# A change to a kernel

A Trainium2 kernel in raw Bass. Each change is traced through the code before it is run; then its result is given, and at the end why.

## The inputs

From the reference program:

~~~python
kernel_name = 'mk_lm_tower_d1_tok_ids1024_r4_ac8eb6'
~~~

The reference program's inputs, by name, type and shape:

~~~text
x: int32 [2, 2048]
L0_tok_emb: float32 [8000, 256]
L0_tok_wq: float32 [256, 256]
L0_tok_bq: float32 [256]
L0_tok_wk: float32 [256, 256]
L0_tok_bk: float32 [256]
L0_tok_wv: float32 [256, 256]
L0_tok_bv: float32 [256]
L0_tok_wo: float32 [256, 256]
L0_tok_bo: float32 [256]
L0_attn_f_in_w: float32 [1024, 256]
L0_attn_f_conv_w: float32 [512, 4]
L0_attn_f_conv_b: float32 [512]
L0_attn_f_xproj_w: float32 [48, 512]
L0_attn_f_dt_w: float32 [512, 16]
L0_attn_f_dt_b: float32 [512]
L0_attn_f_A_log: float32 [512, 16]
L0_attn_f_D: float32 [512]
L0_attn_f_out_w: float32 [256, 512]
L0_attn_b_in_w: float32 [1024, 256]
L0_attn_b_conv_w: float32 [512, 4]
L0_attn_b_conv_b: float32 [512]
L0_attn_b_xproj_w: float32 [48, 512]
L0_attn_b_dt_w: float32 [512, 16]
L0_attn_b_dt_b: float32 [512]
L0_attn_b_A_log: float32 [512, 16]
L0_attn_b_D: float32 [512]
L0_attn_b_out_w: float32 [256, 512]
L0_ffn_U1: float32 [256, 64]
L0_ffn_V1: float32 [64, 1024]
L0_ffn_b1: float32 [1024]
L0_ffn_U2: float32 [1024, 64]
L0_ffn_V2: float32 [64, 256]
L0_ffn_b2: float32 [256]
~~~

## The kernel

This version passes the check below. Parts that the changes do not touch are left out, as marked.

~~~python
import concourse.bass as bass
from concourse import mybir
from contextlib import ExitStack, contextmanager
import numpy as np
FP32 = mybir.dt.float32
BF16 = mybir.dt.bfloat16
I32 = mybir.dt.int32
U32 = mybir.dt.uint32
ALU = mybir.AluOpType
ACT = mybir.ActivationFunctionType
AX = mybir.AxisListType
P = 128
B, S, D = 2, 2048, 256
T = B * S
VOCAB = 8000
H, DK = 16, 16
HG = 4
G = B * H // HG
PARTS = 3
# ... lines 20 to 23 left out
CH = 512
NC = S // CH
NT = S // P
KD = D // P
VW = 32
LN_EPS = 1e-5
DI, DS, DC, R = 512, 16, 4, 16
ND = DI // P
# ... lines 32 to 37 left out
def semaphores(nc):
    taken = []
    def sem(name, start=ONE):
        taken.append(nc.alloc_semaphore(name=name))
        if start:
            nc.sync.sem_inc(taken[-1], start)
        return taken[-1]
    yield sem
    nc.clear_and_free_semaphores(taken)
# ... lines 47 to 52 left out
def embed_and_project(nc, sem, x, emb, weights, biases, q_scr, k_scr, v_all):
    with ExitStack() as ctx:
        def sb(name, shape, dt):
            return ctx.enter_context(nc.sbuf_tensor(name, shape, dt))
        def pb(name, shape, dt):
            return ctx.enter_context(nc.psum_tensor(name, shape, dt))
        ident = sb("p_ident", [P, P], FP32)
# ... lines 60 to 71 left out
        parts = [sb(f"p_parts{n}", [P, 2, PARTS, KD, CH], BF16) for n in "qk"]
# ... lines 73 to 76 left out
        w_in = sem("w_in")
# ... lines 78 to 94 left out
        with nc.Block() as block:
            @block.sync
            def _(sp):
                sp.dma_start(ids_i[:, :], x.rearrange("b (n p) -> (b n) p", p=P)).then_inc(ids_in, 16)
                for w, src in zip(w_sb, weights):
                    sp.dma_start(w[:, :, :], src.rearrange("(k p) n -> p k n", p=P)).then_inc(w_in, 16)
                for bc, src in zip(b_col, biases):
                    sp.dma_start(bc[:, :], src.rearrange("(k p) -> p k", p=P),
                                 allow_slow_non_contiguous=True).then_inc(w_in, 16)
                sp.dma_start(bv_row[:, :], biases[2].partition_broadcast(P)).then_inc(w_in, 16)
                for b, c, n, buf in chunks(sp):
                    for a, scr in enumerate((q_scr, k_scr)):
                        sp.wait_ge(parts_ok[a], ONE + n + 1)
                        for i in range(PARTS):
                            dst = scr[i, bass.ds(b, 1), :, bass.ds(c * CH, CH)].rearrange("b (k p) s -> p (b k) s", p=P)
                            sp.dma_start(dst, parts[a][:, buf, i]).then_inc(stored[a][buf], 16)
# ... lines 111 to 127 left out
            def _(pe):
                pe.wait_ge(ident_ok, ONE + 1)
                pe.wait_ge(ids_step, ONE + 4)
                nc.tensor.transpose(ps_t[:, 0, 0:NI], ids_f[:, 3], ident[0:NI, 0:NI]).then_inc(ids_col, 1)
                pe.wait_ge(ids_ok, ONE + 1)
                pe.wait_ge(w_in, ONE + 96)
# ... lines 134 to 160 left out
            def _(act):
                act.wait_ge(w_in, ONE + 96)
                for b, c, n, buf in chunks(act):
                    act.wait_ge(ht_ps, ONE + n + 1)
                    nc.scalar.activation(hT[:, buf], ps_t[:, :, :], ACT.Copy).then_inc(ht_ok, 1)
                    for a in range(2):
                        act.wait_ge(mm_done[a], ONE + n + 1)
                        act.wait_ge(parts_ok[a], ONE + n)
                        for m in range(KD):
                            nc.scalar.activation(full[a][:, m], ps_qk[a][:, m], ACT.Identity,
                                                 bias=b_col[a][:, m:m + 1]).then_inc(full_ok[a], 1)
            @block.vector
            def _(dve):
# ... lines 174 to 176 left out
                nc.vector.tensor_scalar(ids_f[:, 1], ids_f[:, 0], 0.0, float(VOCAB), ALU.is_lt, ALU.mult).then_inc(ids_step, 1)
                dve.wait_ge(ids_step, ONE + 2)
                nc.vector.tensor_tensor(ids_f[:, 2], ids_f[:, 0], ids_f[:, 1], ALU.add).then_inc(ids_step, 1)
# ... lines 180 to 183 left out
                dve.wait_ge(w_in, ONE + 96)
                for b, c, n, buf in chunks(dve):
                    for a in range(2):
                        dve.wait_ge(full_ok[a], ONE + KD * n + KD)
                        dve.wait_ge(stored[a][buf], ONE + (n - buf) * 8 * PARTS)
                        part = [parts[a][:, buf, i] for i in range(PARTS)]
                        done = (n * 2 + a) * 3
                        nc.vector.tensor_copy(part[0], full[a][:, :, :]).then_inc(step, 1)
                        dve.wait_ge(step, ONE + done + 1)
                        nc.vector.tensor_tensor(rest[:, :, :], full[a][:, :, :], part[0], ALU.subtract).then_inc(step, 1)
                        dve.wait_ge(step, ONE + done + 2)
                        nc.vector.tensor_copy(part[1], rest[:, :, :]).then_inc(step, 1)
                        dve.wait_ge(step, ONE + done + 3)
                        nc.vector.tensor_tensor(part[2], rest[:, :, :], part[1], ALU.subtract).then_inc(parts_ok[a], 1)
                        dve.wait_ge(parts_ok[a], ONE + n + 1)
                    dve.wait_ge(v_mm, ONE + n + 1)
                    for g in range(H // HG):
                        cols = slice(g * HG * DK, (g + 1) * HG * DK)
# ... lines 202 to 206 left out
def weight_transposes(nc, sem, sb, ident, banks, dirs, win_scr, xp_scr, dtw_scr, ow_scr):
    win = sb("w_in", [P, 2, 2 * DI // P, D], FP32)
# ... lines 209 to 218 left out
    for z in range(2):
# ... lines 220 to 223 left out
        for k in range(ND):
            cols = slice(k * P, (k + 1) * P)
# ... lines 226 to 231 left out
    def load(eng):
        for z, w in enumerate(dirs):
            eng.dma_start(win[:, z], w["in_w"].rearrange("(m p) k -> p m k", p=P)).then_inc(loaded, 16)
# ... lines 235 to 239 left out
    def transpose(pe, i):
        src, rows, cols, _ = blocks[i]
# ... lines 242 to 245 left out
        nc.tensor.transpose(banks[i % len(banks)][0:cols, 0:rows], src, ident[0:rows, 0:rows]).then_inc(transposed, 1)
    def copy(act, i):
        _, rows, cols, dsts = blocks[i]
# ... lines 249 to 254 left out
    def store(eng):
        eng.wait_ge(copied, ONE + len(blocks))
        for z in range(2):
            eng.dma_start(win_scr[z].rearrange("(k p) m -> p k m", p=P), win_t[:, z]).then_inc(stored, 16)
# ... lines 259 to 262 left out
def attention(nc, sem, q_scr, k_scr, v_all, o_scr, weights):
    with ExitStack() as ctx:
        def sb(name, shape, dt):
            return ctx.enter_context(nc.sbuf_tensor(name, shape, dt))
# ... lines 267 to 273 left out
        ident = sb("a_ident", [P, P], BF16)
# ... lines 275 to 308 left out
        def bank(i):
# ... lines 310 to 323 left out
        with nc.Block() as block:
# ... lines 325 to 373 left out
            def _(pool):
# ... lines 375 to 380 left out
                nc.gpsimd.tensor_copy(ident32[:, :], ident[:, :]).then_inc(ident32_ok, 1)
# ... lines 382 to 413 left out
            def _(pe):
# ... lines 415 to 431 left out
                def transpose_neg(m, read):
# ... lines 433 to 435 left out
                    nc.tensor.transpose(ps_n, neg_parts[:, :, :].rearrange("p a m -> p (a m)"),
                                        ident[:, :]).then_inc(neg_ps, 1)
# ... lines 438 to 442 left out
                def chunk(g, buf, c, v_buf, m_buf, m_c, with_neg):
                    e = g * NC + c
                    pe.wait_ge(neg_in, ONE + 16 * PARTS * (e + 1))
                    taken = 0
# ... lines 447 to 452 left out
                    for t in range(NT):
                        maximum()
                        for half in range(2):
                            pe.wait_ge(exped, ONE + e * NT * 2 + t * 2 + half + 1)
# ... lines 457 to 506 left out
            def _(act):
                def copy_neg(m):
                    act.wait_ge(neg_ps, ONE + m + 1)
                    act.wait_ge(neg_in, ONE + 16 * PARTS * m)
                    nc.scalar.activation(neg_rows[:, :], ps_n, ACT.Copy).then_inc(neg_t, 1)
                def copy_out(e):
                    act.wait_ge(pv_done, ONE + NT * e)
                    act.wait_ge(o_stored, ONE + 16 * HG * (e - 1))
                    nc.scalar.activation(o_sb[:, :], ps_o[:, :], ACT.Copy).then_inc(o_copied, 1)
                def chunk(g, c, first, with_neg):
                    e = g * NC + c
                    for t in range(NT):
                        if t >= 1 or not first:
                            act.wait_ge(pv_done, ONE + e * NT + t - 1)
                        for half in range(2):
                            if with_neg and t == 3 and half == 1:
                                copy_neg(e + 1)
                            act.wait_ge(scored, ONE + e * NT * 2 + t * 2 + half + 1)
# ... lines 525 to 534 left out
                def body(g, buf, first, last):
                    chunk(g, 0, first, True)
# ... lines 537 to 544 left out
            def _(dve):
                def maxima(m):
                    for i in range(BLK):
# ... lines 548 to 550 left out
                        nc.vector.reduce_max(mx[:, i // NC, i % NC:i % NC + 1], bank(i), AX.X).then_inc(m_maxed, 1)
# ... lines 552 to 560 left out
def normalize(nc, dve, h, stats, mv, std, rstd, xn, sems, n):
    step, mv_ok, std_ok, xn_ok = sems
    for t in range(4):
        last = nc.vector.bn_stats(stats[:, t], h[:, t])
# ... lines 565 to 568 left out
        last = nc.vector.bn_aggr(mv[:, t], stats[:, t])
# ... lines 570 to 573 left out
    for t in range(4):
        last = nc.vector.tensor_scalar(xn[:, t], h[:, t], mv[:, t, 0:1], rstd[:, t:t + 1], ALU.subtract, ALU.mult)
# ... lines 576 to 592 left out
def attention_out(nc, sem, o_scr, inv_scr, wo, bo, h_scr, xn_scr):
    with ExitStack() as ctx:
        def sb(name, shape, dt):
            return ctx.enter_context(nc.sbuf_tensor(name, shape, dt))
        def pb(name, shape, dt):
            return ctx.enter_context(nc.psum_tensor(name, shape, dt))
        ident = sb("o_ident", [P, P], FP32)
        w = sb("o_w", [P, KD, D], FP32)
        bias = sb("o_bias", [P, D], FP32)
# ... lines 602 to 614 left out
        w_in, cleared, ident_ok = sem("o_w_in"), sem("o_cleared"), sem("o_ident_ok")
# ... lines 616 to 622 left out
        with nc.Block() as block:
            @block.sync
            def _(sp):
                sp.dma_start(w[:, :, :], wo.rearrange("(k p) n -> p k n", p=P)).then_inc(w_in, 16)
                sp.dma_start(bias[:, :], bo.partition_broadcast(P)).then_inc(w_in, 16)
# ... lines 628 to 642 left out
            def _(pool):
                identity(nc.gpsimd, ident[:, :], cleared, ident_ok)
                nc.gpsimd.memset(eps[:, :], LN_EPS).then_inc(eps_ok, 1)
            @block.tensor
            def _(pe):
                pe.wait_ge(w_in, ONE + 32)
                pe.wait_ge(ident_ok, ONE + 1)
                def transposes(n, buf):
                    pe.wait_ge(xn_ok, ONE + n + 1)
                    pe.wait_ge(t_ok, ONE + n - buf)
                    for t in range(4):
                        for k in range(KD):
                            last = nc.tensor.transpose(ps_t[:, buf, k, t * P:(t + 1) * P], xn[:, buf, t, k * P:(k + 1) * P],
                                                       ident[:, :])
# ... lines 657 to 667 left out
            def _(act):
# ... lines 669 to 676 left out
                for b, c, n, buf in batch_chunks(act):
                    act.wait_ge(mv_ok, ONE + n + 1)
                    nc.scalar.activation(std[:, :], mv[:, :, 1], ACT.Sqrt, bias=eps[:, :]).then_inc(std_ok, 1)
                    act.wait_ge(t_ps, ONE + n + 1)
                    act.wait_ge(x_stored[buf], ONE + (n - buf) * 8)
                    nc.scalar.activation(xt[:, buf], ps_t[:, buf], ACT.Copy).then_inc(t_ok, 1)
# ... lines 683 to 690 left out
            def _(dve):
                def scale(n, buf):
                    dve.wait_ge(in_ok[buf], ONE + (n - buf) * 32 + 64)
                    dve.wait_ge(h_ps, ONE + n - buf)
                    nc.vector.tensor_tensor(o_n[:, buf], o_in[:, buf], inv[:, buf], ALU.mult).then_inc(on_ok, 1)
                def norm(n, buf):
                    dve.wait_ge(h_ps, ONE + n + 1)
                    dve.wait_ge(h_stored[buf], ONE + (n - buf) * 8)
                    nc.vector.tensor_tensor(h[:, buf], ps_h[:, buf], bias[:, None, :].to_broadcast([P, 4, D]),
                                            ALU.add).then_inc(h_ok, 1)
                    dve.wait_ge(h_ok, ONE + n + 1)
                    dve.wait_ge(t_ps, ONE + n - buf)
                    normalize(nc, dve, h[:, buf], stats, mv, std[:, :], rstd[:, :], xn[:, buf], (step, mv_ok, std_ok, xn_ok), n)
                dve.wait_ge(sums_in, ONE + 16 * NC)
                nc.vector.reciprocal(sums[:, :], sums[:, :]).then_inc(inv_ok, 1)
                dve.wait_ge(w_in, ONE + 32)
                in_steps(dve, scale, norm)
NX = 2
# ... lines 709 to 715 stand in the diff
def mamba(nc, sem, dirs, win_scr, xp_scr, dtw_scr, xn_scr, y_scr, c_scr):
    with ExitStack() as ctx:
        def sb(name, shape, dt):
            return ctx.enter_context(nc.sbuf_tensor("m_" + name, shape, dt))
        def pb(name, shape, dt):
            return ctx.enter_context(nc.psum_tensor("m_" + name, shape, dt))
        def s_(name):
            return sem("m_" + name, 0)
        STEPS = 2 * B * NC
        LAST = STEPS * TILES
        def where(s):
            z, b, p = s // (B * NC), s // NC % B, s % NC
            return z, b, p, (NC - 1 - p if z else p)
        ident = sb("ident", [P, P], FP32)
        win = sb("win", [P, KD, 2 * DI], FP32)
        wxp = sb("wxp", [P, 2, ND, XPW], FP32)
        wdt = sb("wdt", [XPW, 2, DI], FP32)
# ... lines 733 to 743 stand in the diff
        proj = sb("proj", [XPW, 2, CH], FP32)
        bt = sb("bt", [P, 2, NTB, DS], FP32)
        delta = sb("delta", [P, 2, ND, CH], FP32)
        du = sb("du", [P, ND, CH], FP32)
        dut = sb("dut", [P, 2, NTB, DI], FP32)
        cb = sb("cb", [P, 2, CQ, CH], FP32)
        bu = sb("bu", [P, NBU, NTB, DI], FP32)
        da = sb("da", [P, NDA, CH], FP32)
        hs = sb("hs", [P, NHS, CH], FP32)
        g = sb("g", [P, NG, CH], FP32)
        carry = sb("carry", [P, DS, ND], FP32)
        ps_y = pb("ps_y", [P, ND, CH], FP32)
# ... lines 756 to 762 stand in the diff
        capped, e_ok, ln_ok, halo_ok = s_("capped"), s_("e_ok"), s_("ln_ok"), s_("halo_ok")
        c_out, c_in = s_("c_out"), [s_("c_in0"), s_("c_in1")]
# ... lines 765 to 778 stand in the diff
                eng.wait_ge(conved, u * ND + j - CONV + 1)
            elif DELTA <= j < Z:
# ... lines 781 to 805 stand in the diff
                def load_xn(s):
                    z, b, p, c = where(s)
                    if s >= 2:
# ... lines 809 to 820 stand in the diff
                def load_c(s, h):
                    n = s * (DS // CQ) + h
                    if n >= 2:
                        sp.wait_ge(g_ok, (n - 1) * CQ * ND)
                    if h == 0:
                        sp.wait_ge(c_out, 16 * (s + 1))
                    sp.dma_start(cb[:, n % 2], c_scr[s % 2, h * CQ:(h + 1) * CQ].partition_broadcast(P)).then_inc(c_in[n % 2], 16)
                def store_y(s):
                    z, b, p, c = where(s)
# ... lines 830 to 836 stand in the diff
                        sp.dma_start(cols[:, z, i], w[name].rearrange("(k p) -> p k", p=P),
                                     allow_slow_non_contiguous=True).then_inc(w_in, 16)
                    sp.dma_start(a_cur[:, z], w["A_log"].rearrange("(k p) n -> p k n", p=P)).then_inc(w_in, 16)
                    sp.dma_start(wxp[:, z], xp_scr[z]).then_inc(w_in, 16)
                    for first in (X_DT, X_DT2):
                        sp.dma_start(wdt[first:first + R, z], dtw_scr[z]).then_inc(w_in, 16)
                load_xn(1)
                store_c(0)
                load_c(0, 0)
                for s in range(STEPS):
# ... lines 847 to 852 stand in the diff
                            store_c(s + 1)
# ... lines 854 to 860 stand in the diff
                sp.wait_ge(stored, 16 * STEPS)
# ... lines 862 to 867 stand in the diff
                    if s:
                        pool.wait_ge(filled, number[s - 1, DUT + NTB - 1] + 1)
                    for dt in range(ND):
                        last = nc.gpsimd.tensor_tensor(du[:, dt], delta[:, s % 2, dt], xc[:, s % 2, dt], ALU.mult)
                    last.then_inc(du_ok, 1)
                make_du(0)
                for t in range(LAST):
                    s, k = divmod(t, TILES)
                    n = k // ND
                    quarter = s * (DS // CQ) + n // CQ
                    if k % (CQ * ND) == 0:
                        pool.wait_ge(c_in[quarter % 2], 16 * (quarter // 2 + 1))
                    if t >= NG:
# ... lines 881 to 886 stand in the diff
            def _(pe):
                def fill(s, j, part):
                    z, b, p, c = where(s if s < STEPS else 0)
                    q, f = s % 2, number[s, j]
                    bank = ps_a[:, f % NA]
                    first, final = part == 0, part == parts[j] - 1
                    if f >= NA and first:
                        evacuated(pe, f - NA)
# ... lines 895 to 904 stand in the diff
                        if dt == 0:
                            pe.wait_ge(y_ok, (s - 1) * ND)
                        for tb in range(NTB):
                            last = nc.tensor.transpose(bank[:, tb * P:(tb + 1) * P], zs[:, q, tb, dt * P:(dt + 1) * P], ident[:, :])
# ... lines 909 to 925 stand in the diff
                        last = nc.tensor.matmul(bank[0:XPW], wxp[:, z, part], xc[:, q, part], start=first, stop=final)
                    elif j == BT:
                        pe.wait_ge(taken, takes[s, PROJ])
                        for tb in range(NTB):
                            last = nc.tensor.transpose(bank[:, tb * DS:(tb + 1) * DS], proj[X_B:X_B + DS, q, tb * P:(tb + 1) * P],
                                                       ident[X_B:X_B + DS, X_B:X_B + DS])
                    elif j < Z:
                        dt = j - DELTA
                        rows = slice(X_DT2, X_DT2 + R) if dt % 2 else slice(X_DT, X_DT + R)
                        last = nc.tensor.matmul(bank, wdt[rows, z, dt * P:(dt + 1) * P], proj[rows, q], start=True, stop=True)
                    else:
                        tb = j - DUT
                        if tb == 0:
                            pe.wait_ge(du_ok, s + 1)
                        for dt in range(ND):
                            last = nc.tensor.transpose(bank[:, dt * P:(dt + 1) * P], du[:, dt, tb * P:(tb + 1) * P], ident[:, :])
                    if final:
                        last.then_inc(filled, 1)
# ... lines 944 to 950 stand in the diff
                        last = nc.tensor.transpose(ps_x[:, t % NX, tb * P:(tb + 1) * P],
                                                   bu[:, (s * DS + n) % NBU, tb, i * P:(i + 1) * P], ident[:, :])
                    last.then_inc(bu_ps, 1)
                def add(t):
                    s, k = divmod(t, TILES)
                    n, i = divmod(k, ND)
                    if n == 0 and s:
                        pe.wait_ge(y_ok, (s - 1) * ND + i + 1)
                    pe.wait_ge(g_ok, t + 1)
                    for tb in range(NTB):
                        last = nc.tensor.matmul(ps_y[:, i, tb * P:(tb + 1) * P], g[:, t % NG, tb * P:(tb + 1) * P], ident[:, :],
# ... lines 962 to 988 stand in the diff
            def _(act):
                def take(s, j):
# ... lines 991 to 1006 stand in the diff
                        nc.scalar.activation(ysb[:, j - YT], bank, ACT.Copy).then_inc(taken, 1)
                    elif j == PROJ:
                        if s >= 2:
                            act.wait_ge(c_out, 16 * (s - 1))
                        nc.scalar.activation(proj[:, q], bank[0:XPW], ACT.Copy).then_inc(taken, 1)
                    elif j == BT:
                        nc.scalar.activation(bt[:, q].rearrange("p t n -> p (t n)"), bank[:, 0:NTB * DS], ACT.Copy).then_inc(taken, 1)
                    elif j < DUT:
                        nc.scalar.activation(zs[:, q, j - Z], bank, ACT.Copy).then_inc(taken, 1)
                    else:
# ... lines 1017 to 1023 stand in the diff
                def softplus(s, half):
                    dts = slice(half * 2, half * 2 + 2)
                    act.wait_ge(capped, s * ND + half * 2 + 2)
                    nc.scalar.activation(delta[:, s % 2, dts], delta[:, s % 2, dts], ACT.Exp).then_inc(e_ok, 1)
                    act.wait_ge(e_ok, s * 2 + half + 1)
                    nc.scalar.activation(delta[:, s % 2, dts], delta[:, s % 2, dts], ACT.Ln, bias=1.0).then_inc(ln_ok, 1)
                def stage_a(s, j):
                    if j == SILU:
                        if s < STEPS:
                            silu_x(s)
                        if s:
                            silu_z(s - 1)
                        nc.scalar.preload_act_table_set("natural_log_exp_and_others")
                    elif j >= SOFTPLUS:
                        if s < STEPS:
                            softplus(s, j - SOFTPLUS)
                    elif (s, j) in number:
                        take(s, j)
                act.wait_ge(w_in, 16 * 16)
# ... lines 1043 to 1054 stand in the diff
                act.wait_ge(a_ok, 1)
                for tb in range(NTB):
                    turn(0, tb)
                for t in range(LAST):
                    s, k = divmod(t, TILES)
                    n, i = divmod(k, ND)
                    z, q = where(s)[0], s % 2
                    if k == 0:
                        act.wait_ge(delta_ok, (s + 1) * ND)
                    if s * DS + n + 1 < STEPS * DS:
                        turn(s * DS + n + 1, i)
# ... lines 1066 to 1073 stand in the diff
            def _(dve):
                def take_conv(s, j):
                    z, b, p, c = where(s)
                    q, f = s % 2, number[s, j]
# ... lines 1078 to 1085 stand in the diff
                        dve.wait_ge(du_ok, s - 1)
                    dve.wait_ge(filled, f + 1)
                    nc.vector.tensor_scalar(delta[:, q, dt], ps_a[:, f % NA], cols[:, where(s)[0], 1, dt:dt + 1], CAP, ALU.add, ALU.min
                                            ).then_inc(capped, 1)
                def join(s, dt):
                    q, f = s % 2, number[s, DELTA + dt]
                    dve.wait_ge(ln_ok, s * 2 + dt // 2 + 1)
                    nc.vector.scalar_tensor_tensor(out=delta[:, q, dt], in0=ps_a[:, f % NA], scalar=cols[:, where(s)[0], 1, dt:dt + 1],
                                                   in1=delta[:, q, dt], op0=ALU.add, op1=ALU.max).then_inc(delta_ok, 1)
                def stage_a(s, j):
                    if j >= JOIN:
                        join(s, j - JOIN)
                    elif j >= DELTA:
                        cap(s, j - DELTA)
                    else:
                        take_conv(s, j)
                def gate(s, i):
                    dve.wait_ge(z_ok, s + 1)
                    dve.wait_ge(summed, s * TILES + (DS - 1) * ND + i + 1)
                    gated = zs[:, s % 2, :, i * P:(i + 1) * P]
                    nc.vector.tensor_tensor(gated, ps_y[:, i].rearrange("p (t d) -> p t d", d=P), gated, ALU.mult).then_inc(y_ok, 1)
                dve.wait_ge(w_in, 16 * 16)
# ... lines 1108 to 1121 stand in the diff
                    n, i = divmod(k, ND)
                    rev = slice(None, None, -1) if z else slice(None)
                    end = 0 if z else CH - 1
                    if t >= NHS:
                        dve.wait_ge(g_ok, t - NHS + 1)
                    if p and i == 0:
                        dve.wait_ge(carry_ok, (s // NC * (NC - 1) + p - 1) * DS + n + 1)
                    dve.wait_ge(da_ok, t + 1)
                    dve.wait_ge(bu_ps, t + 1)
                    nc.vector.tensor_tensor_scan(hs[:, t % NHS, rev], da[:, t % NDA, rev], ps_x[:, t % NX, rev],
                                                 carry[:, n, i:i + 1] if p else 0.0, ALU.mult, ALU.add).then_inc(h_ok, 1)
                    if i == ND - 1 and p < NC - 1:
                        first = t % NHS - (ND - 1)
                        dve.wait_ge(h_ok, t + 1)
# ... lines 1136 to 1143 stand in the diff
    NF = FF // P
    NY = 2 * DI // P
    NCH = T // CH
    with ExitStack() as ctx:
        def sb(name, shape, dt):
            return ctx.enter_context(nc.sbuf_tensor("ffn_" + name, shape, dt))
        def pb(name, shape, dt):
            return ctx.enter_context(nc.psum_tensor("ffn_" + name, shape, dt))
        ident = sb("ident", [P, P], FP32)
# ... lines 1153 to 1175 left out
        def s_(name, start=ONE):
            return sem("ffn_" + name, start)
        w_in, cleared, ident_ok, eps_ok = s_("w_in"), s_("cleared"), s_("ident_ok"), s_("eps_ok")
        wo_in = s_("wo_in")
        y_in = [s_("y_in0"), s_("y_in1")]
        h_ps, h_ok = s_("h_ps"), s_("h_ok")
        step, mv_ok, std_ok, xn_ok = s_("step"), s_("mv_ok"), s_("std_ok"), s_("xn_ok")
        t_ps, t_ok, p_ps, p_ok = s_("t_ps"), s_("t_ok"), s_("p_ps"), s_("p_ok")
        g_ps, g_ok, q_ps, q_ok, o_ps = s_("g_ps"), s_("g_ok"), s_("q_ps"), s_("q_ok"), s_("o_ps")
        hb_ok, res_ok = s_("hb_ok"), s_("res_ok")
        stored = [s_("stored0"), s_("stored1")]
# ... lines 1187 to 1192 left out
        with nc.Block() as block:
# ... lines 1194 to 1206 left out
            def _(pool):
                identity(nc.gpsimd, ident[:, :], cleared, ident_ok)
                nc.gpsimd.memset(eps[:, :], LN_EPS).then_inc(eps_ok, 1)
            @block.tensor
            def _(pe):
# ... lines 1212 to 1219 left out
                def transposes(n, buf):
                    pe.wait_ge(xn_ok, ONE + n + 1)
                    pe.wait_ge(t_ok, ONE + n)
                    for t in range(4):
                        for k in range(KD):
                            last = nc.tensor.transpose(ps_t[:, k, t * P:(t + 1) * P], xn[:, buf, t, k * P:(k + 1) * P], ident[:, :])
# ... lines 1226 to 1256 left out
                pe.wait_ge(w_in, ONE + 6 * 16)
# ... lines 1258 to 1261 left out
            def _(act):
                def root(n):
                    act.wait_ge(mv_ok, ONE + n + 1)
                    nc.scalar.activation(std[:, :], mv[:, :, 1], ACT.Sqrt, bias=eps[:, :]).then_inc(std_ok, 1)
                def copy_t(n):
                    act.wait_ge(t_ps, ONE + n + 1)
                    nc.scalar.activation(xt[:, :, :], ps_t[:, :, :], ACT.Copy).then_inc(t_ok, 1)
                def body(n, buf, last_chunk):
                    act.wait_ge(p_ps, ONE + n + 1)
                    nc.scalar.activation(pt[:, :], ps_pq[:, :], ACT.Copy).then_inc(p_ok, 1)
                    for m in range(NF):
# ... lines 1273 to 1275 left out
                        nc.scalar.activation(hid[:, buf, m], ps_g[m % 2][:, :], ACT.Gelu_apprx_tanh,
                                             bias=bias1[:, m:m + 1]).then_inc(g_ok, 1)
                    act.wait_ge(q_ps, ONE + n + 1)
                    nc.scalar.activation(qt[:, :], ps_pq[:, :], ACT.Copy).then_inc(q_ok, 1)
# ... lines 1280 to 1284 left out
                act.dma_start(bias2[:, :], b2.partition_broadcast(P)).then_inc(w_in, 16)
                act.dma_start(wu1[:, :, :], u1.rearrange("(k p) r -> p k r", p=P)).then_inc(w_in, 16)
                act.dma_start(bias1[:, :], b1.rearrange("(k p) -> p k", p=P), allow_slow_non_contiguous=True).then_inc(w_in, 16)
                act.dma_start(wv1[:, :], v1).then_inc(w_in, 16)
                act.dma_start(wu2[:, :, :], u2.rearrange("(k p) r -> p k r", p=P)).then_inc(w_in, 16)
                act.dma_start(wv2[:, :], v2).then_inc(w_in, 16)
                act.wait_ge(eps_ok, ONE + 1)
                act.wait_ge(w_in, ONE + 6 * 16)
# ... lines 1293 to 1299 left out
            def _(dve):
                def norm(n, buf):
                    dve.wait_ge(h_ps, ONE + n + 1)
                    dve.wait_ge(y_in[buf], ONE + (n - buf) * 24 + 48)
                    nc.vector.tensor_tensor(h[:, buf], ps_h[:, :, :], h[:, buf], ALU.add).then_inc(h_ok, 1)
# ... lines 1305 to 1307 left out
                    nc.vector.tensor_tensor(res[:, buf], h[:, buf], bias2[:, None, :].to_broadcast([P, 4, D]),
                                            ALU.add).then_inc(hb_ok, 1)
                def finish(n, buf):
                    dve.wait_ge(hb_ok, ONE + n + 1)
                    dve.wait_ge(o_ps, ONE + n + 1)
                    nc.vector.tensor_tensor(res[:, buf], ps_h[:, :, :], res[:, buf], ALU.add).then_inc(res_ok, 1)
# ... lines 1314 to 1317 left out
                dve.wait_ge(w_in, ONE + 6 * 16)
                norm(0, 0)
                chunks(dve, body)
def lm_tower(nc, a, out):
# ... lines 1322 to 1330 left out
    win_scr = scratch("win_scr", [2, D, 2 * DI], FP32)
# ... lines 1332 to 1337 left out
    with nc.sbuf_tensor("v_all", [P, B, H // HG, NT, HG * DK], FP32) as v_all:
# ... lines 1339 to 1341 left out
        with semaphores(nc) as sem:
            attention(nc, sem, q_scr, k_scr, v_all, o_scr, (dirs, win_scr, xp_scr, dtw_scr, ow_scr))
    with semaphores(nc) as sem:
        attention_out(nc, sem, o_scr, inv_scr, a["L0_tok_wo"], a["L0_tok_bo"], h_scr, xn_scr)
    with semaphores(nc) as sem:
        mamba(nc, sem, dirs, win_scr, xp_scr, dtw_scr, xn_scr, y_scr, c_scr)
# ... lines 1348 to 1364 left out
~~~

## The check

Each version is built for the chip and then run in the instruction-level simulator with its race detector on. The run must end, and the outputs must be finite and agree with the reference within bounds. A version can fail by a data race, a semaphore race, a deadlock, NaN or inf, wrong values, a read of memory that it has not written, or a refusal by the build. The simulator fills memory that was never written with NaN and refuses most reads of bytes that still belong to an earlier tile.

## Change 1, to the kernel above

~~~diff
--- before.py
+++ after.py
@@ -709,7 +709,8 @@
 NA = 2
 TILES = ND * DS
 NTB = CH // P
-NDA, NHS, NG, NBU = 5, 8, 4, 3
+NDA, NHS, NG, NBU = 7, 8, 5, 3
+HB = DC - 1
 LAG = 4
 CQ = 2
 CAP = 20.0
@@ -733,11 +734,11 @@
         conv_w = sb("conv_w", [P, 2, ND, DC], FP32)
         cols = sb("cols", [P, 2, 3, ND], FP32)
         a_cur = sb("a_cur", [P, 2, ND, DS], FP32)
-        taps = sb("taps", [P, 2, ND, DC, P], FP32)
-        skips = sb("skips", [P, 2, ND, P], FP32)
+        taps = sb("taps", [P, 2, ND, DC - 1, P], FP32)
         xn = sb("xn", [P, 2, KD, CH], FP32)
-        xh = sb("xh", [P, ND, CH], FP32)
-        halo = sb("halo", [P, ND, DC - 1], FP32)
+        xh = sb("xh", [P, ND, HB + CH + HB], FP32)
+        skip = sb("skip", [P, CH], FP32)
+        nothing = sb("nothing", [P, ND, HB], FP32)
         xc = sb("xc", [P, 2, ND, CH], FP32)
         zs = sb("zs", [P, 2, NTB, DI], FP32)
         ysb = sb("ysb", [P, ND, CH], FP32)
@@ -756,7 +757,7 @@
         ps_x = pb("ps_x", [P, NX, CH], FP32)
         ps_a = pb("ps_a", [P, NA, CH], FP32)
         cleared, ident_ok = sem("m_cleared"), sem("m_ident_ok")
-        w_in, win_in, xn_in = s_("w_in"), s_("win_in"), [s_("xn_in0"), s_("xn_in1")]
+        w_in, win_x, win_z, xn_in = s_("w_in"), s_("win_x"), s_("win_z"), [s_("xn_in0"), s_("xn_in1")]
         taps_ok, a_exp, a_ok = s_("taps_ok"), s_("a_exp"), s_("a_ok")
         filled, taken, conved = s_("filled"), s_("taken"), s_("conved")
         z_ok, x_ok, delta_ok, du_ok = s_("z_ok"), s_("x_ok"), s_("delta_ok"), s_("du_ok")
@@ -765,14 +766,42 @@
         bt_ok, da_ok, bu_ps, h_ok, carry_ok = s_("bt_ok"), s_("da_ok"), s_("bu_ps"), s_("h_ok"), s_("carry_ok")
         g_ok, summed, y_ok = s_("g_ok"), s_("summed"), s_("y_ok")
         stored = s_("stored")
+        skip_ok, skipped = s_("skip_ok"), s_("skipped")
+        bt_dve, zero_ok = s_("bt_dve"), s_("zero_ok")
         XH, CONV, YT, PROJ, BT, DELTA, Z, DUT = 0, 4, 8, 12, 13, 14, 18, 22
         FILLS = 26
-        sequence = [*range(XH, YT), *range(PROJ, Z), *range(YT, PROJ), Z, *range(DUT, DUT + NTB), *range(Z + 1, DUT)]
-        order = [(u, j) for u in range(STEPS + 2) for j in sequence
-                 if (2 <= u if YT <= j < PROJ else u < STEPS)]
+        PE_AT = {XH: (-8, -7), XH + 1: (-6, -5), XH + 2: (-3, -2), XH + 3: (0, 1),
+                 CONV: (4, 5, 6), CONV + 1: (8, 9, 10), CONV + 2: (12, 13, 14), CONV + 3: (16, 17, 18),
+                 YT: (20,), YT + 1: (21,), YT + 2: (24,), YT + 3: (25,), PROJ: (26, 27, 28, 29),
+                 Z: (30, 31), BT: (32,), DELTA: (35,), DELTA + 1: (35,), DELTA + 2: (40,), DELTA + 3: (40,),
+                 Z + 1: (46, 47), Z + 2: (48, 49), Z + 3: (50, 51),
+                 DUT: (52,), DUT + 1: (53,), DUT + 2: (54,), DUT + 3: (55,)}
+        SILU, SOFTPLUS = FILLS, FILLS + 2
+        ACT_AT = {XH: -3, XH + 1: -1, XH + 2: 2, XH + 3: 5, SILU: 24, YT: 25, YT + 1: 26, YT + 2: 28, YT + 3: 29,
+                  PROJ: 33, Z: 35, BT: 36, SOFTPLUS: 39, SOFTPLUS + 1: 45,
+                  Z + 1: 51, Z + 2: 53, Z + 3: 55, DUT: 56, DUT + 1: 57, DUT + 2: 58, DUT + 3: 59}
+        JOIN = FILLS
+        DVE_AT = {CONV: 6, CONV + 1: 10, CONV + 2: 14, CONV + 3: 18,
+                  DELTA: 35, DELTA + 1: 36, JOIN: 38, JOIN + 1: 39,
+                  DELTA + 2: 40, DELTA + 3: 41, JOIN + 2: 43, JOIN + 3: 44}
+        DU_AT = 44
+        GATE_AT = 2
+        SKIP_AT = (2, 5, 8, 13)
+        parts = {j: len(PE_AT[j]) for j in PE_AT}
+        def exists(u, j):
+            return 2 <= u if YT <= j < PROJ else u < STEPS
+        order = sorted(((u, j) for u in range(STEPS + 2) for j in PE_AT if exists(u, j)),
+                       key=lambda x: (x[0] * TILES + PE_AT[x[1]][0], x[1]))
         by_act = [(u, j) for u, j in order if not (CONV <= j < YT or DELTA <= j < Z)]
         number = {x: f for f, x in enumerate(order)}
         takes = {x: f + 1 for f, x in enumerate(by_act)}
+        def due(at, slot):
+            found = [(u, j) for j, k in at.items() for u in range(STEPS + 2) if (u - 1) * TILES + k == slot]
+            return sorted(found, key=lambda x: x[1])
+        def by_dve(m):
+            return m % 2 == 1
+        def scaled_by_act(m):
+            return (m + 1) * NTB - (m + 1) // 2
         def evacuated(eng, f):
             u, j = order[f]
             if CONV <= j < YT:
@@ -781,25 +810,6 @@
                 eng.wait_ge(delta_ok, u * ND + j - DELTA + 1)
             else:
                 eng.wait_ge(taken, takes[u, j])
-        parts = {j: KD if j < CONV or Z <= j < DUT else DC if j < YT else ND if j == PROJ else 1 for j in sequence}
-        PE_FROM = {0: XH, 2: XH + 1, 4: XH + 2, 6: XH + 3,
-                   8: CONV, 12: CONV + 1, 16: CONV + 2, 20: CONV + 3,
-                   28: PROJ, 33: BT, 34: DELTA, 40: DELTA + 2,
-                   44: YT, 45: YT + 1, 46: YT + 2, 47: YT + 3, 48: Z,
-                   50: DUT, 51: DUT + 1, 52: DUT + 2, 53: DUT + 3, 54: Z + 1, 56: Z + 2, 58: Z + 3}
-        PE_AT = {k + part: (j, part) for k, j in PE_FROM.items() for part in range(parts[j])}
-        SKIP_AT = 5
-        SILU, SOFTPLUS = FILLS, FILLS + 1
-        ACT_AT = {5: XH, 7: XH + 1, 9: XH + 2, 11: XH + 3,
-                  27: SILU, 35: PROJ, 37: BT, 39: SOFTPLUS, 45: SOFTPLUS + 1,
-                  48: YT, 49: YT + 1, 50: YT + 2, 51: YT + 3, 53: Z,
-                  54: DUT, 55: DUT + 1, 56: DUT + 2, 57: DUT + 3, 59: Z + 1, 61: Z + 2, 63: Z + 3}
-        JOIN = FILLS
-        DVE_AT = {11: CONV, 15: CONV + 1, 19: CONV + 2, 23: CONV + 3,
-                  34: DELTA, 35: DELTA + 1, 37: JOIN, 38: JOIN + 1,
-                  40: DELTA + 2, 41: DELTA + 3, 43: JOIN + 2, 44: JOIN + 3}
-        DU_AT = 44
-        GATE_AT = 2
         with nc.Block() as block:
             @block.sync
             def _(sp):
@@ -809,12 +819,14 @@
                         sp.wait_ge(filled, number[s - 2, Z + NTB - 1] + 1)
                     sp.dma_start(xn[:, s % 2], xn_scr[b, :, c * CH:(c + 1) * CH].rearrange("(k p) s -> p k s", p=P)
                                  ).then_inc(xn_in[s % 2], 16)
-                def load_win(z):
+                def load_win_x(z):
+                    if z:
+                        sp.wait_ge(filled, number[STEPS // 2 - 1, XH + ND - 1] + 1)
+                    sp.dma_start(win[:, :, 0:DI], win_scr[z][:, 0:DI].rearrange("(k p) m -> p k m", p=P)).then_inc(win_x, 16)
+                def load_win_z(z):
                     if z:
                         sp.wait_ge(filled, number[STEPS // 2 - 1, Z + NTB - 1] + 1)
-                    for half in range(2):
-                        sp.dma_start(win[:, :, half * DI:(half + 1) * DI],
-                                     win_scr[z][:, half * DI:(half + 1) * DI].rearrange("(k p) m -> p k m", p=P)).then_inc(win_in, 16)
+                    sp.dma_start(win[:, :, DI:2 * DI], win_scr[z][:, DI:2 * DI].rearrange("(k p) m -> p k m", p=P)).then_inc(win_z, 16)
                 def store_c(s):
                     sp.wait_ge(taken, takes[s, PROJ])
                     sp.dma_start(c_scr[s % 2], proj[X_C:X_C + DS, s % 2]).then_inc(c_out, 16)
@@ -830,7 +842,8 @@
                     sp.wait_ge(taken, takes[s + 2, YT + ND - 1])
                     sp.dma_start(y_scr[z][b, :, c * CH:(c + 1) * CH].rearrange("(k p) s -> p k s", p=P), ysb[:, :]).then_inc(stored, 16)
                 load_xn(0)
-                load_win(0)
+                load_win_x(0)
+                load_win_z(0)
                 for z, w in enumerate(dirs):
                     sp.dma_start(conv_w[:, z], w["conv_w"].rearrange("(k p) c -> p k c", p=P)).then_inc(w_in, 16)
                     for i, name in enumerate(("conv_b", "dt_b", "D")):
@@ -847,6 +860,8 @@
                     load_c(s, 1)
                     if s + 2 < STEPS:
                         load_xn(s + 2)
+                    if s == STEPS // 2 - 2:
+                        load_win_x(1)
                     for h in range(2, DS // CQ):
                         load_c(s, h)
                         if h == 6 and s + 1 < STEPS:
@@ -854,7 +869,7 @@
                     if s > 0:
                         store_y(s - 1)
                     if s == STEPS // 2 - 2:
-                        load_win(1)
+                        load_win_z(1)
                     if s + 1 < STEPS:
                         load_c(s + 1, 0)
                 store_y(STEPS - 1)
@@ -862,6 +877,8 @@
             @block.gpsimd
             def _(pool):
                 identity(nc.gpsimd, ident[:, :], cleared, ident_ok)
+                nc.gpsimd.memset(nothing[:, :, :], 0.0).then_inc(zero_ok, 1)
+                pool.wait_ge(w_in, 16 * 16)
                 def make_du(s):
                     pool.wait_ge(delta_ok, (s + 1) * ND)
                     pool.wait_ge(x_ok, s + 1)
@@ -881,6 +898,11 @@
                         pool.wait_ge(summed, t - NG + 1)
                     pool.wait_ge(h_ok, t + 1)
                     nc.gpsimd.tensor_tensor(g[:, t % NG], hs[:, t % NHS], cb[:, quarter % 2, n % CQ], ALU.mult).then_inc(g_ok, 1)
+                    i = k % ND
+                    if n == SKIP_AT[i]:
+                        if s or i:
+                            pool.wait_ge(skipped, s * ND + i)
+                        nc.gpsimd.tensor_scalar(skip[:, :], xc[:, s % 2, i], cols[:, where(s)[0], 2, i:i + 1], None, ALU.mult).then_inc(skip_ok, 1)
                     if k == DU_AT and s + 1 < STEPS:
                         make_du(s + 1)
             @block.tensor
@@ -895,10 +917,12 @@
                     if j < CONV:
                         if j == XH and first:
                             pe.wait_ge(xn_in[q], 16 * (s // 2 + 1))
-                            pe.wait_ge(win_in, 16 * 2 * (z + 1))
+                            pe.wait_ge(win_x, 16 * (z + 1))
                         last = nc.tensor.matmul(bank, win[:, part, j * P:(j + 1) * P], xn[:, q, part], start=first, stop=final)
                     elif Z <= j < DUT:
                         tb = j - Z
+                        if first:
+                            pe.wait_ge(win_z, 16 * (z + 1))
                         last = nc.tensor.matmul(bank, xn[:, q, part, tb * P:(tb + 1) * P], win[:, part, DI:2 * DI], start=first, stop=final)
                     elif YT <= j < PROJ:
                         dt = j - YT
@@ -909,17 +933,11 @@
                     elif j < YT:
                         dt = j - CONV
                         if dt == 0 and first:
-                            pe.wait_ge(taps_ok, 2 * z + 1)
+                            pe.wait_ge(taps_ok, z + 1)
                             pe.wait_ge(taken, takes[s, XH + ND - 1])
-                        back = part
-                        here, there = (slice(0, CH - back), slice(back, CH)) if z else (slice(back, CH), slice(0, CH - back))
-                        last = nc.tensor.matmul(bank[:, here], taps[:, z, dt, DC - 1 - back], xh[:, dt, there],
-                                                start=first, stop=final and p == 0)
-                        for tap in range(DC - 1 if p and final else 0):
-                            back = DC - 1 - tap
-                            here, there = (slice(CH - back, CH), slice(0, back)) if z else (slice(0, back), slice(DC - 1 - back, DC - 1))
-                            last = nc.tensor.matmul(bank[:, here], taps[:, z, dt, tap], halo[:, dt, there],
-                                                    start=False, stop=tap == DC - 2)
+                        back = part + 1
+                        start = HB + back if z else HB - back
+                        last = nc.tensor.matmul(bank, taps[:, z, dt, DC - 1 - back], xh[:, dt, start:start + CH], start=first, stop=final)
                     elif j == PROJ:
                         if first:
                             pe.wait_ge(x_ok, s + 1)
@@ -944,7 +962,8 @@
                 def inject(t):
                     s, k = divmod(t, TILES)
                     n, i = divmod(k, ND)
-                    pe.wait_ge(bt_ok, (s * DS + n + 1) * NTB)
+                    pe.wait_ge(bt_ok, scaled_by_act(s * DS + n))
+                    pe.wait_ge(bt_dve, (s * DS + n + 1) // 2)
                     if t >= NX:
                         pe.wait_ge(h_ok, t - NX + 1)
                     for tb in range(NTB):
@@ -962,27 +981,29 @@
                                                 is_transpose=True, start=n == 0 and tb == 0,
                                                 stop=n == DS - 1 and tb == NTB - 1)
                     last.then_inc(summed, 1)
-                    if n == SKIP_AT:
+                    if n == SKIP_AT[i] + 1:
+                        pe.wait_ge(skip_ok, s * ND + i + 1)
                         for tb in range(NTB):
-                            nc.tensor.matmul(ps_y[:, i, tb * P:(tb + 1) * P], xc[:, s % 2, i, tb * P:(tb + 1) * P], skips[:, where(s)[0], i],
-                                             start=False, stop=False)
+                            last = nc.tensor.matmul(ps_y[:, i, tb * P:(tb + 1) * P], skip[:, tb * P:(tb + 1) * P], ident[:, :],
+                                                    is_transpose=True, start=False, stop=False)
+                        last.then_inc(skipped, 1)
                 pe.wait_ge(w_in, 16 * 16)
                 pe.wait_ge(ident_ok, ONE + 1)
                 pe.wait_ge(taps_ok, 2)
-                for j in sequence:
-                    if (0, j) in number:
-                        for part in range(parts[j]):
-                            fill(0, j, part)
+                for u, j in order:
+                    for part in range(parts[j]):
+                        if (u - 1) * TILES + PE_AT[j][part] < 0:
+                            fill(u, j, part)
                 for t in range(LAST + LAG):
-                    s, k = divmod(t, TILES)
                     if t < LAST:
                         inject(t)
                     if t >= LAG:
                         add(t - LAG)
-                    if t < LAST and k in PE_AT and (s + 1, PE_AT[k][0]) in number:
-                        fill(s + 1, *PE_AT[k])
-                        if PE_AT[k][0] in (DELTA, DELTA + 2):
-                            fill(s + 1, PE_AT[k][0] + 1, 0)
+                    if t < LAST:
+                        for part in range(DC):
+                            for u, j in due({j: k[part] for j, k in PE_AT.items() if part < len(k)}, t):
+                                if (u, j) in number:
+                                    fill(u, j, part)
                 for j in range(YT, PROJ):
                     fill(STEPS + 1, j, 0)
             @block.scalar
@@ -991,16 +1012,19 @@
                     z, b, p, c = where(s if s < STEPS else 0)
                     q, f = s % 2, number[s, j]
                     bank = ps_a[:, f % NA]
-                    if j == XH and s:
-                        act.wait_ge(filled, number[s - 1, CONV + ND - 1] + 1)
-                        if p:
+                    if j == XH:
+                        if s:
+                            act.wait_ge(filled, number[s - 1, CONV + ND - 1] + 1)
+                            act.wait_ge(conved, s * ND)
                             act.wait_ge(taken, takes[s - 1, XH + ND - 1])
-                            nc.scalar.activation(halo[:, :, :], xh[:, :, 0:DC - 1] if z else xh[:, :, CH - (DC - 1):CH], ACT.Copy
-                                                 ).then_inc(halo_ok, 1)
-                            act.wait_ge(halo_ok, s // NC * (NC - 1) + p)
+                        else:
+                            act.wait_ge(zero_ok, 1)
+                        kept = nothing[:, :, :] if p == 0 else xh[:, :, HB:2 * HB] if z else xh[:, :, CH:CH + HB]
+                        nc.scalar.activation(xh[:, :, HB + CH:] if z else xh[:, :, 0:HB], kept, ACT.Copy).then_inc(halo_ok, 1)
+                        act.wait_ge(halo_ok, s + 1)
                     act.wait_ge(filled, f + 1)
                     if j < CONV:
-                        nc.scalar.activation(xh[:, j], bank, ACT.Copy).then_inc(taken, 1)
+                        nc.scalar.activation(xh[:, j, HB:HB + CH], bank, ACT.Copy).then_inc(taken, 1)
                     elif j < PROJ:
                         if j == YT and s > 2:
                             act.wait_ge(stored, 16 * (s - 2))
@@ -1017,7 +1041,9 @@
                         nc.scalar.activation(dut[:, q, j - DUT], bank, ACT.Copy).then_inc(taken, 1)
                 def silu_x(s):
                     act.wait_ge(conved, (s + 1) * ND)
-                    nc.scalar.activation(xc[:, s % 2], xc[:, s % 2], ACT.Silu).then_inc(x_ok, 1)
+                    for dt in range(ND):
+                        last = nc.scalar.activation(xc[:, s % 2, dt], xc[:, s % 2, dt], ACT.Silu, bias=cols[:, where(s)[0], 0, dt:dt + 1])
+                    last.then_inc(x_ok, 1)
                 def silu_z(s):
                     act.wait_ge(taken, takes[s, Z + NTB - 1])
                     nc.scalar.activation(zs[:, s % 2], zs[:, s % 2], ACT.Silu).then_inc(z_ok, 1)
@@ -1043,12 +1069,15 @@
                 nc.scalar.activation(a_cur[:, :], a_cur[:, :], ACT.Exp).then_inc(a_exp, 1)
                 act.wait_ge(a_exp, 1)
                 nc.scalar.activation(a_cur[:, :], a_cur[:, :], ACT.Copy, scale=-1.0).then_inc(a_ok, 1)
-                for k in sorted(ACT_AT):
-                    stage_a(0, ACT_AT[k])
+                for slot in range(-TILES, 0):
+                    for u, j in due(ACT_AT, slot):
+                        stage_a(u, j)
                 def turn(m, tb):
                     s, n = divmod(m, DS)
                     if n == 0:
                         act.wait_ge(taken, takes[s, DUT + tb])
+                    if by_dve(m) and tb == NTB - 1:
+                        return
                     if m >= NBU:
                         act.wait_ge(bu_ps, (m - NBU + 1) * ND)
                     nc.scalar.activation(bu[:, m % NBU, tb], dut[:, s % 2, tb], ACT.Copy, scale=bt[:, s % 2, tb, n:n + 1]).then_inc(bt_ok, 1)
@@ -1066,8 +1095,8 @@
                     if t >= NDA:
                         act.wait_ge(h_ok, t - NDA + 1)
                     nc.scalar.activation(da[:, t % NDA], delta[:, q, i], ACT.Exp, scale=a_cur[:, z, i, n:n + 1]).then_inc(da_ok, 1)
-                    if k in ACT_AT:
-                        stage_a(s + 1, ACT_AT[k])
+                    for u, j in due(ACT_AT, t):
+                        stage_a(u, j)
                 for j in range(YT, PROJ):
                     take(STEPS + 1, j)
             @block.vector
@@ -1078,8 +1107,9 @@
                     if s >= 2 and j == CONV:
                         dve.wait_ge(summed, (s - 1) * TILES)
                     dve.wait_ge(filled, f + 1)
-                    nc.vector.tensor_scalar(xc[:, q, j - CONV], ps_a[:, f % NA], cols[:, z, 0, j - CONV:j - CONV + 1], None, ALU.add
-                                            ).then_inc(conved, 1)
+                    dt = j - CONV
+                    nc.vector.scalar_tensor_tensor(out=xc[:, q, dt], in0=xh[:, dt, HB:HB + CH], scalar=conv_w[:, z, dt, DC - 1:DC],
+                                                   in1=ps_a[:, f % NA], op0=ALU.mult, op1=ALU.add).then_inc(conved, 1)
                 def cap(s, dt):
                     q, f = s % 2, number[s, DELTA + dt]
                     if s >= 2 and dt == 0:
@@ -1108,14 +1138,19 @@
                 dve.wait_ge(ident_ok, ONE + 1)
                 for z in range(2):
                     for dt in range(ND):
-                        for tap in range(DC):
+                        for tap in range(DC - 1):
                             last = nc.vector.tensor_scalar(taps[:, z, dt, tap], ident[:, :], conv_w[:, z, dt, tap:tap + 1], None, ALU.mult)
                     last.then_inc(taps_ok, 1)
-                    for dt in range(ND):
-                        last = nc.vector.tensor_scalar(skips[:, z, dt], ident[:, :], cols[:, z, 2, dt:dt + 1], None, ALU.mult)
-                    last.then_inc(taps_ok, 1)
-                for k in sorted(DVE_AT):
-                    stage_a(0, DVE_AT[k])
+                def turn(m):
+                    s, n = divmod(m, DS)
+                    dve.wait_ge(taken, takes[s, DUT + NTB - 1])
+                    if m >= NBU:
+                        dve.wait_ge(bu_ps, (m - NBU + 1) * ND)
+                    nc.vector.tensor_scalar(bu[:, m % NBU, NTB - 1], dut[:, s % 2, NTB - 1], bt[:, s % 2, NTB - 1, n:n + 1], None, ALU.mult
+                                            ).then_inc(bt_dve, 1)
+                for slot in range(-TILES, 0):
+                    for u, j in due(DVE_AT, slot):
+                        stage_a(u, j)
                 for t in range(LAST):
                     s, k = divmod(t, TILES)
                     z, b, p, c = where(s)
@@ -1136,8 +1171,11 @@
                         nc.vector.reduce_max(carry[:, n, :], hs[:, first:first + ND, end:end + 1], AX.X).then_inc(carry_ok, 1)
                     if s and k in range(GATE_AT, GATE_AT + ND):
                         gate(s - 1, k - GATE_AT)
-                    if s + 1 < STEPS and k in DVE_AT:
-                        stage_a(s + 1, DVE_AT[k])
+                    for u, j in due(DVE_AT, t):
+                        if u < STEPS:
+                            stage_a(u, j)
+                    if i == 1 and by_dve(s * DS + n + 1) and s * DS + n + 1 < STEPS * DS:
+                        turn(s * DS + n + 1)
                 for i in range(ND):
                     gate(STEPS - 1, i)
 def mamba_out_and_ffn(nc, sem, y_scr, ow_scr, h_scr, u1, v1, b1, u2, v2, b2, out):
~~~

### Trace

1. The hunks in order.
 - Constants: NDA 5→7, NG 4→5, HB=3.
 - SBUF: `taps` loses a tap, `skips` and `halo` go, `xh` becomes [P,4,518], `skip` and `nothing` are new.
 - Semaphores: `win_in` splits into `win_x` and `win_z`; `skip_ok`, `skipped`, `bt_dve`, `zero_ok` are new.
 - Schedule: slot tables, `order` sorted by first slot, `due`, `by_dve`, `scaled_by_act`.
 - Sync: split window loads. Pool: memset of `nothing`, the skip product.
 - PE: three-tap convolution from the padded `xh`, skip by transpose, fills by slot.
 - ACT: halo copy inside `xh`, Silu with bias, `turn` skips odd m at tb 3.
 - DVE: convolution's last tap, `turn` for odd m, fewer taps.

2. Space. `taps` goes from 2·4·4·128·4 = 16384 to 12288 bytes, `skips` frees 4096, `halo` 48. `xh` grows 8192→8288, `skip` adds 2048, `nothing` 48, `da` 4096 and `g` 2048. Net: -4096-4096-48+96+2048+48+4096+2048 = +96 bytes per partition. The total cannot be formed, as `XPW` is omitted, and growth is small. PSUM is unchanged: 4+2+2 = 8 banks.

3. Does `order` equal the PE's issue order? Order sorts by first slot, then j. Every fill with several parts occupies slots before the next first slot: XH+3 (0,1), CONV 4..6, 8..10, 12..14, 16..18, YT 20, 21, 24, 25, PROJ 26..29, Z 30,31, BT 32, DELTA 35 twice, 40 twice, Z+1 46,47 up to DUT+3 55. XH of the next unit is at -8,-7 relative, that is slots 56,57; then 58,59 and 61,62; XH+3 at 64,65 relative to the former. No first slot collides across units. Two DELTAs at 35 come in j order from `due`. Numbers therefore follow issue order.

4. Prologue on PE: `for u, j in order` with slot <0. Unit 0 is entirely negative: (0-1)*64+55 = -9. Unit 1: slots -8..-2 for XH..XH+2, and XH+3 at 0,1 is left for the loop. Unit 2 starts at 56. So the prologue is a prefix. Last: u = STEPS+1 has YT fills at (16+1-1)*64+20 = 1044 while LAST = 16*64 = 1024; those are filled after the loop. u = STEPS=16: YT at 980 inside. XH for u=16 does not exist in `order`, and PE tests `in number`.

5. Prologue stalls on the 2-bank ring. Fill f waits evacuation of f-2. ACT and DVE prologue orders by slot: ACT unit 0 XH..XH+3 at -67,-65,-62,-59; range(-TILES,0) begins at -64! For u=0, slot = -64+k, and XH at k=-3 gives -67, XH+1 at k=-1 gives -65. These are below -64, so `for slot in range(-TILES, 0)` never issues take(0, XH) and take(0, XH+1). Is there another place? The loop `for t in range(LAST)` has slots ≥0; the tail takes only YT. Question: are omitted lines doing it? The visible ACT lines between `a_ok` and `turn` show only this loop, in one hunk. Lines 1043–1054 of the old file cover that region and are shown in it apart from a few before and after.

6. Check `due` again: `(u - 1) * TILES + k == slot` with u from 0. For u=0, k=-3: -64-3 = -67. Not in -64..-1. With u=1, k=-3: -3, which is in range: take(1, XH). So unit 0's XH and XH+1 are matched by no slot.

7. The lines just before the ACT loop remain to be considered. The context after `act.wait_ge(w_in, 16 * 16)` jumps from old line 1041 to the hunk at 1043; old line 1042 lies between. The before listing prints `act.wait_ge(w_in, 16 * 16)` ahead of "lines 1043 to 1054", so that line is 1042 itself, and the hunk's first context line is 1043, `a_cur ... ACT.Exp`. Nothing unseen lies between the stage definitions and the loop, and `turn` follows the loop at once.

8. Consequence by hand. PE: f=0 (0,XH), f=1 (0,XH+1) fill banks 0 and 1 after `xn_in` and `win_x`≥16. f=2 (0,XH+2) calls `evacuated(pe, 0)`: u,j = (0,XH), so `taken ≥ takes[(0,XH)]` = 1. ACT's first stage entry is slot -62, (0,XH+2): take waits `filled ≥ f+1` = 3 with f=2. The halo copy is skipped, since j != XH. `filled` is 2 at that point, as PE cannot issue fill 2 before `taken` reaches 1. `taken` is incremented only by ACT's take, which is blocked.

9. Could anything else raise `taken`? `.then_inc(taken, 1)` appears only in the ACT branches of `take`; `taken` starts at 0 by `s_`. DVE's first stage, CONV of unit 0 at slot -58, waits `filled ≥ 5`. Pool's `make_du(0)` waits on `delta_ok`. ACT at `filled ≥ 3`, PE at `taken ≥ 1`: a closed circle on every schedule. The Trainium skill's PSUM page states that ScalarE queues are strict FIFO, so no later take can pass the blocked one.

10. DVE's `range(-TILES, 0)`: CONV at 6 gives -58, all its unit-0 entries are within range, so only ACT loses entries.

11. Other places, briefly. Skip: PE waits `skip_ok` s*4+i+1; Pool waits `skipped` s*4+i before overwriting `skip`, and the slots n 2,5,8,13 rise with i, so numbering agrees. `scaled_by_act(m)` for m=0 is 4, m=1 is 7, matching odd m's missing tb 3; `bt_dve` (m+1)//2 gives 0,1. `conv` offsets: z=0, back=1 starts at 2, reading original position -1, correct. Conv bias moves into Silu, consistent. `kept` for z=0 takes xh[512:515], the last three columns, correct.

12. Weighing. The lost takes of unit 0 come before any of the other new accesses matter, and the wait cycle holds under every timing. The forecast is a hang at PE's third fill, with ACT waiting for `filled` 3 and PE for `taken` 1.

Verdict before the run: it deadlocks (chance of passing: 4 in 100).

### Result

The version deadlocked.

~~~text
DeadlockException: Deadlock detected!
simulate(): machine quiescent with 45 timeline(s) still parked — deadlock:
  core 0 I-10204: parked on SemWait { wait: SyncWait { sync_type: semaphore, id: 111, ant_name: Some("m_taken"), wait_mode: sem_ge_imm, wait_value: Some(5), wait_reg: None }, receive_overhead_ns: 0 }
  core 0 I-10580: parked on SemWait { wait: SyncWait { sync_type: semaphore, id: 115, ant_name: Some("m_delta_ok"), wait_mode: sem_ge_imm, wait_value: Some(4), wait_reg: None }, receive_overhead_ns: 8 }
  core 0 I-14024: parked on SemWait { wait: SyncWait { sync_type: semaphore, id: 111, ant_name: Some("m_taken"), wait_mode: sem_ge_imm, wait_value: Some(1), wait_reg: None }, receive_overhead_ns: 29 }
  core 0 I-28448: parked on SemWait { wait: SyncWait { sync_type: semaphore, id: 110, ant_name: Some("m_filled"), wait_mode: sem_ge_imm, wait_value: Some(3), wait_reg: None }, receive_overhead_ns: 8 }
[cut]
~~~

## Trying a fix

Steps 5 to 8 found this fault. In the cut message, `m_taken` 1 is PE in `evacuated(pe, 0)`, `m_filled` 3 is ACT's `take(0, XH + 2)`, `m_taken` 5 is `store_c(0)`, and `m_delta_ok` 4 is `make_du(0)`. ACT's prologue must reach slot -67.

~~~diff
--- before.py
+++ after.py
@@ -1070,5 +1070,5 @@
                 act.wait_ge(a_exp, 1)
                 nc.scalar.activation(a_cur[:, :], a_cur[:, :], ACT.Copy, scale=-1.0).then_inc(a_ok, 1)
-                for slot in range(-TILES, 0):
+                for slot in range(min(ACT_AT.values()) - TILES, 0):
                     for u, j in due(ACT_AT, slot):
                         stage_a(u, j)
~~~

The range now starts at -67, so ACT takes (0, XH) at -67 and (0, XH + 1) at -65, and its order matches `takes`. The added slots match nothing else, and DVE's first entry at -58 was already covered. No space or semaphore is added. The remaining risk is a fault in the halo, skip or split `turn` paths that the early hang hid; their counts agree on recounting and the two-bank ring closes no circle. Chance of passing: 87 in 100.

The patched version passed the check.

The run confirms that ACT's prologue now issues unit 0's first two takes and that no other fault stops the program in the check; the patched version was not run on a chip. The patch cures the fault. It adds no wait beyond those inside the two takes that it restores, and it gives up no part of the change. DVE's prologue range already reaches its first entry, so no other place needs mending. The counts forecast for the skip and halo paths met no contradiction.

## Why change 1 failed

The rule comes from the code: a `wait_ge` above the semaphore's present value is met only by an increment that is issued, and a slot table issues only what its loop's range reaches. Before the change `for k in sorted(ACT_AT)` called `stage_a(0, ACT_AT[k])` for every key, so no entry could fall below a bound. A chip would hang too, since the semaphore values cannot arrive and ScalarE's queue is strict FIFO; a chip was not run.

The trace in hindsight. Step 5 decided it, with steps 6 to 9 closing the circle, and the message shows the two waits that step 8 forecast. One slip in step 5: the old lines "are shown in it apart from a few before and after"; the hunk header `-1043,12` covers old lines 1043 to 1054, so they are all printed, as step 7 then relies on. The other numbers recount correctly, including the +96 bytes, 1044 against 1024, and DVE's -58 in step 10. The result settles the doubt over unseen ACT lines. The pass of the patched version shows no fault in the skip and convolution counts of step 11; it settles nothing about the chip.

To carry over. When a hand schedule gains negative slots, compute the earliest slot of the first unit for each engine and check that every prologue loop's lower bound reaches it, especially where one engine's prologue has no lower bound and another's has.
